# A change to a kernel

A Trainium2 kernel in Tile. Each change is traced through the code before it is run; then its result is given, and at the end why.

## The inputs

From the reference program:

~~~python
kernel_name = 'mk_adj_resnorm_d4_adj_64_d46c98'
~~~

The reference program's inputs, by name, type and shape:

~~~text
x: float32 [3327, 64]
adj: float32 [3327, 3327]
L0_gnn_W: float32 [64, 128]
L1_gnn_weight: float32 [64, 64]
L1_gnn_bias: float32 [64]
L2_gnn_W: float32 [128, 64]
L2_gnn_b: float32 [64]
L3_gnn_weight: float32 [64, 64]
L3_gnn_bias: float32 [64]
~~~

## The kernel

This version passes the check below. Parts that the changes do not touch are left out, as marked.

~~~python
from contextlib import ExitStack
import concourse.bass as bass
import concourse.tile as tile
from concourse import mybir
from concourse._compat import with_exitstack
from concourse.masks import make_identity
FP = mybir.dt.float32
BF = mybir.dt.bfloat16
I32 = mybir.dt.int32
U16 = mybir.dt.uint16
U8 = mybir.dt.uint8
AF = mybir.ActivationFunctionType
ALU = mybir.AluOpType
AX = mybir.AxisListType
PSUM = bass.MemoryType.PSUM
N = 3327
P = 128
NB = 26
NP = NB * P
D = 64
CH = 832
HC = CH // 2
NCH = NP // CH
ORDER = (0, 3, 1, 2)
GROUPS = {0: (0, 6), 3: (20, 26), 1: (6, 13), 2: (13, 20)}
ORDER2 = (2, 3, 1, 0)
GROUPS2 = {2: (13, 19), 3: (19, 26), 1: (7, 13), 0: (0, 7)}
GB = 7
PAIRS = [0, 1, 2, 3, 4, 5, 10, 11, 12, 6, 7, 8, 9]
EARLY = 9
LN_EPS = 1e-5
MIN_NORM = 1e-15
MAP_MIN = 1e-15
TANH_CLIP = 1.0 - 1e-5
N0 = 0.25
C1, C2, C3 = 0.666678, 0.39892487, 0.31451103
LN_SHIFT = 40
RSQRT_MAGIC = 1597463007.0
S_FAR = 60.0
F3 = -0.40563387
FD = -1.39663527
FB = 0.04357218
FG = 1.76325574
NEAR_SS = S_FAR * LN_EPS / (1.0 - S_FAR / D) if S_FAR < D else 1e30
MAX_NEIGH = 100
LATE_RANKS = 3
LATE_LAG = 2
# ... lines 48 to 56 left out
LATE_AT = 3
L3_ENGINES = "VSVVS"
BITS_AHEAD = 9
L3_FIRST = "VVSVSS"
L3_MADE = (6, 6, 7, 8, 9, 11, 13)
L3_LATER = 12
AHEAD3 = (4, 5)
L3_AMONG = {2: (1, 3, 5, 7, 9, 11, 12), 3: range(13)}
L3_LEFT = 16
L3_BESIDE = 12
LAST_PAIR = 3
# ... lines 68 to 82 left out
):
    nc = tc.nc
    const = ctx.enter_context(tc.tile_pool(name="const", bufs=1))
    nodes = ctx.enter_context(tc.tile_pool(name="nodes", bufs=1))
    small = ctx.enter_context(tc.tile_pool(name="small", bufs=2))
    adjp = ctx.enter_context(tc.tile_pool(name="adjp", bufs=4))
    yp = ctx.enter_context(tc.tile_pool(name="yp", bufs=2))
    w0 = const.tile([D, 2, D], FP, name="w0")
    nc.scalar.dma_start(out=w0, in_=w0t.rearrange("(t k) f -> k t f", t=2))
    ident = const.tile([P, P], FP, name="ident")
    make_identity(nc, ident)
    basis = const.tile([D, D], FP, name="basis")
# ... lines 95 to 101 left out
    def issue_after(ins, other):
        tc.add_manual_dep(
            ins.ins, other.ins.name,
            mybir.DependencyInfo(mybir.DependencyClass.NoSync, mybir.DependencyReason.DATA),
            reason="order",
        )
    def turn(t, dst, behind=None):
        m = const.tile([P, 2], FP, name="turn_m", bufs=2)[0 : t.shape[0], :]
        issued = nc.vector.tensor_reduce(m[:, 0:1], t, axis=AX.X, op=ALU.add)
        if behind is not None:
            issue_after(issued, behind)
        nc.vector.scalar_tensor_tensor(
            m[:, 1:2], m[:, 0:1], -0.125, t[:, 0:1], op0=ALU.mult, op1=ALU.add
        )
        nc.vector.tensor_scalar(m[:, 1:2], m[:, 1:2], 1.0 / 7, None, op0=ALU.mult)
        nc.vector.tensor_scalar(dst[:, 1:D], t[:, 1:D], m[:, 1:2], None, op0=ALU.add)
        return nc.vector.tensor_scalar(dst[:, 0:1], m[:, 0:1], 0.125, None, op0=ALU.mult)
    nc.vector.tensor_add(w0[:, 0, :], w0[:, 0, :], ident[0:D, 0:D])
    w0r = const.tile([D, 2, D], FP, name="w0r")
    for k in range(2):
        turned = turn(w0[:, k, :], w0r[:, k, :])
    w1s = const.tile([D, D], FP, name="w1s")
    w2s = const.tile([D, 2, D], FP, name="w2s")
    w3s = const.tile([D, D], FP, name="w3s")
    b2s = const.tile([1, D], FP, name="b2s")
    bias = {name: const.tile([P, 1, D], FP, name=f"bias_{name}") for name in ("b1", "b3")}
    def load_weights():
        nc.sync.dma_start(out=w1s, in_=w1)
        nc.sync.dma_start(out=w2s, in_=w2.rearrange("(t k) f -> k t f", t=2))
        nc.sync.dma_start(out=w3s, in_=w3)
        nc.sync.dma_start(out=b2s, in_=b2.partition_broadcast(1))
        nc.sync.dma_start(out=bias["b1"][:, 0, :], in_=b1.partition_broadcast(P))
        nc.sync.dma_start(out=bias["b3"][:, 0, :], in_=b3.partition_broadcast(P))
    sign = const.tile([P, 1], FP, name="sign")
# ... lines 136 to 138 left out
    exp_bias = const.tile([P, 1], FP, name="exp_bias")
    nc.gpsimd.memset(exp_bias, 0.5 * LN_SHIFT * 0.6931471805599453)
    ln_eps = const.tile([P, 1], FP, name="ln_eps")
    nc.gpsimd.memset(ln_eps, LN_EPS)
    far_bias = const.tile([P, 1], FP, name="far_bias")
    nc.gpsimd.memset(far_bias, FB - 0.5)
    tri = const.tile([P, P], BF, name="tri")
# ... lines 146 to 155 left out
    minus = const.tile([P, P], BF, name="minus")
    nc.gpsimd.memset(minus, -1.0)
    minus_last = const.tile([P, 1], FP, name="minus_last")
    last_bias = const.tile([P, 1], FP, name="last_bias")
# ... lines 160 to 165 left out
    nothing = const.tile([P, 1], FP, name="nothing")
    deg = const.tile([P, NB], FP, name="deg")
    ones = const.tile([P, 1], FP, name="ones")
    nc.gpsimd.memset(ones, 1.0)
    real = const.tile([P, NB], FP, name="real")
# ... lines 171 to 175 left out
    near = const.tile([P, NB], FP, name="near_nodes")
    n_near = const.tile([1, 1], I32, name="n_near")
    om = const.tile([P, NB], FP, name="om")
    scale1 = const.tile([P, NB], FP, name="scale1")
    scale2 = const.tile([P, NB], FP, name="scale2")
    w1r = const.tile([D, D], FP, name="w1r")
    wl1 = const.tile([P, D + 2], FP, name="wl1")
    wl2 = const.tile([P, 2 * D], FP, name="wl2")
    nc.gpsimd.memset(wl1, 0.0)
    nc.gpsimd.memset(wl2, 0.0)
    rank = nodes.tile([P, NCH - 1, NB, CH], U8, name="rank")
    xr = nodes.tile([P, NB, D], FP, name="xr")
    nc.gpsimd.memset(xr[:, :, 0:1], 0.0)
    sums = nodes.tile([P, NP], FP, name="sums")
    xu = nodes.tile([P, NB, D + 2], FP, name="xu")
    uw = nodes.tile([P, 2, NP], FP, name="uw")
    ut, wt = uw[:, 0, :], uw[:, 1, :]
    twice = nodes.tile([P, GB, 2, D], FP, name="twice")
    last_a = nodes.tile([P, CH], FP, name="last_a")
    last_more = nodes.tile([P, CH], U8, name="last_more")
    y_last = nodes.tile([P, GB, D], FP, name="y_last")
    ss_last = nodes.tile([P, GB], FP, name="ss_last")
# ... lines 198 to 200 left out
    def load_adj(c, jp, t=None):
        if isinstance(t, list):
            for k in range(2):
                nc.sync.dma_start(out=t[k], in_=adjt[c, 2 * jp + k])
            return t
        if t is None:
            t = adjp.tile([P, 2, CH], FP, name="adj", tag="adj")
        nc.sync.dma_start(out=t, in_=adjt[c, 2 * jp : 2 * jp + 2].rearrange("b p i -> p b i"))
        return t
    class Banks:
        def __init__(self, stack, name):
            self.pool = stack.enter_context(tc.tile_pool(name=name, bufs=1, space=PSUM))
            self.turns = [0, 1, 2]
        def pair(self, which=None):
            if which is None:
                which = self.turns.pop(0)
                self.turns.append(which)
            return self.pool.tile([P, 2, 512], FP, name=f"two{which}", tag=f"two{which}")
        def short(self):
            which = self.turns.pop(0)
            self.turns.insert(1, which)
            return self.pair(which)
        def one(self, which):
            return self.pool.tile([P, 512], FP, name=f"one{which}", tag=f"one{which}")
    def per_block(t, nb, width):
        if len(t.shape) == 3:
            t = t.rearrange("p t c -> p (t c)")
        return t[:, 0 : nb * width].rearrange("p (b f) -> p b f", f=width)
    def col(t, nb, width=D):
        return t[:, 0:nb].unsqueeze(2).to_broadcast([P, nb, width])
    def blocks_of(c, groups=GROUPS):
        return (*groups[c], groups[c][1] - groups[c][0])
    class Work:
        def __init__(self, nb, bank=None):
            self.nb, self.bank, self.tiles = nb, bank, {}
        def __call__(self, name):
            in_psum = ("root", "ss", "s", "a")
            if self.bank is None or name not in in_psum:
                if name not in self.tiles:
                    self.tiles[name] = small.tile([P, GB], FP, name=name, tag=name)
                return self.tiles[name][:, 0 : self.nb]
            k = GB * (D + in_psum.index(name))
            return self.bank[:, k : k + self.nb]
    def root_steps(v, work, result="root"):
        y, h = work("root"), work("part")
        r = y if result == "root" else work(result)
# ... lines 247 to 249 left out
        for step in range(3):
# ... lines 251 to 256 left out
            )
    def rsqrt(v, work, result="root"):
        y, h = work("root"), work("part")
        nc.vector.tensor_scalar(
            y.bitcast(I32), v.bitcast(I32), -0.5, RSQRT_MAGIC, op0=ALU.mult, op1=ALU.add
        )
        nc.vector.tensor_mul(h, v, y)
        nc.vector.tensor_mul(h, h, y)
        nc.vector.scalar_tensor_tensor(h, h, -10.0 / 3, h, op0=ALU.add, op1=ALU.mult)
        nc.vector.scalar_tensor_tensor(y, h, 5.0, y, op0=ALU.add, op1=ALU.mult)
        nc.vector.scalar_tensor_tensor(h, v, -27.0 / 1024, y, op0=ALU.mult, op1=ALU.mult)
        nc.vector.tensor_mul(h, h, y)
        r = y if result == "root" else work(result)
        nc.vector.scalar_tensor_tensor(r, h, 9.0 / 16, y, op0=ALU.add, op1=ALU.mult)
        return r
    def all_of(steps):
        while True:
            try:
                next(steps)
            except StopIteration as end:
                return end.value
    def step(steps, behind):
        issued = next(steps, None)
        if issued is None:
            return False
        if behind is not None:
            for ins in issued if isinstance(issued, list) else [issued]:
                issue_after(ins, behind)
        return True
    def sum_of_squares(y, nb, s, alone=False, sq=None, made=None):
        width = y.shape[2]
        if sq is None:
            sq = small.tile([P, GB, D], FP, name="sq", tag="sq", bufs=1)
        if alone:
            nc.vector.tensor_mul(sq[:, 0:nb, 0:width], y, y)
        else:
            squares = nc.scalar.activation(sq[:, 0:nb, 0:width], y, AF.Square)
            if made is not None:
                made.append(squares)
        return nc.vector.tensor_reduce(s, sq[:, 0:nb, 0:width], axis=AX.X, op=ALU.add)
    def variance(s, work):
        v = work("var")
        return v, nc.vector.tensor_scalar(v, s, 1.0 / D, LN_EPS, op0=ALU.mult, op1=ALU.add)
    def deviation(s, work):
        return rsqrt(variance(s, work)[0], work)
    def table_root(s, work, behind=None):
        y, h = work("root"), work("part")
        issued = nc.scalar.activation(y, s, AF.Abs_reciprocal_sqrt, bias=ln_eps, scale=1.0 / D)
        if behind is not None:
            issue_after(issued, behind)
        nc.vector.scalar_tensor_tensor(h, s, D * LN_EPS, y, op0=ALU.add, op1=ALU.mult)
        nc.vector.tensor_mul(h, h, y)
        nc.vector.scalar_tensor_tensor(y, h, -3.0 * D, y, op0=ALU.add, op1=ALU.mult)
        return y
    def table_norm(s, work):
        y, h = work("root"), work("part")
        nc.scalar.activation(y, s, AF.Abs_reciprocal_sqrt)
        nc.vector.tensor_mul(h, s, y)
        nc.vector.tensor_mul(h, h, y)
        nc.vector.scalar_tensor_tensor(h, h, -10.0 / 3, h, op0=ALU.add, op1=ALU.mult)
        nc.vector.scalar_tensor_tensor(y, h, 5.0, y, op0=ALU.add, op1=ALU.mult)
        return y
    def node_tile(name):
        return yp.tile([P, GB, D], FP, name=name, tag="y")
    def keep_sums(c, acc, row, both=False):
        for h in range(2):
            issued = (nc.vector.tensor_copy if both and h == 0 else nc.scalar.copy)(
                sums[row : row + D, bass.ds(c * CH + h * HC, HC)], acc[h * D : (h + 1) * D, 0:HC]
            )
            if h == 0:
                first = issued
        return first
    def halves(t):
        return t.rearrange("p (h c) -> p h c", h=2)
    def aggregate_pair(acc, x, a2, jp, first, last, behind=None):
        for k in (1, 0):
            a = a2[k] if isinstance(a2, list) else a2[:, k, :]
            for h in range(2):
                issued = nc.tensor.matmul(
                    acc[h * D : (h + 1) * D, 0:HC], lhsT=x[:, 2 * jp + k, 0:D],
                    rhs=a[:, bass.ts(h, HC)],
                    start=(first and k == 1), stop=(last and k == 0),
                )
                if behind is not None:
                    issue_after(issued, behind)
        return issued
    class Ranks:
        def __init__(self, rank, mp, masked):
            self.rank, self.mp, self.masked, self.after = rank, mp, masked, None
        def mask(self, jp, a2):
            mask = self.mp.tile([P, 2, CH], U16, name="mask", tag="m16").bitcast(BF)
            if isinstance(a2, list):
                for k, a in enumerate(a2):
                    issued = nc.vector.tensor_scalar(
                        mask[:, k, :], a, 0.0, None, op0=ALU.not_equal
                    )
            else:
                issued = nc.vector.tensor_scalar(mask, a2, 0.0, None, op0=ALU.not_equal)
            self.masked.append([self, jp, mask, False])
            carry(self.masked)
            return issued
    class Places:
        def __init__(self, banks):
            self.banks, self.turn = banks, 0
        def zero(self):
            t = self.free()
            self.turn = 2 - self.turn
            return t
        def one(self):
            return self.banks.pair(1)
        def free(self):
            return self.banks.pair(self.turn)
    def carry(masked):
        if not masked or masked[0][3]:
            return
        ranks, _, mask, _ = masked[0]
        masked[0][3] = True
        if ranks.after is not None:
            last = mask[P - 32 : P, 1, :]
            ranks.carried = nc.vector.scalar_tensor_tensor(
                halves(last), ranks.after[P - 32 : P, :, 0:HC], minus_last[P - 32 : P, :],
                halves(last), op0=ALU.mult, op1=ALU.add,
            )
    def count(masked, places, left=0, behind=None):
        issued = None
        while len(masked) > left:
# ... lines 383 to 415 left out
    def sums0(c, bank):
        b0, b1_, nb = blocks_of(c)
        last = c == ORDER[-1]
# ... lines 419 to 424 left out
        rd = small.tile([P, GB], FP, name="rd", tag="rd")
# ... lines 426 to 430 left out
        ss = ss_last[:, 0:nb] if last else Work(nb)("ss")
# ... lines 432 to 435 left out
        one, two = scale1[:, b0:b1_], scale2[:, b0:b1_]
# ... lines 437 to 440 left out
        return y, ss
    def features0(c, y, ss, work, aside=False):
        b0, b1_, nb = blocks_of(c)
        half, s, inverse, a = work("vn"), work("s"), work("var"), work("a")
# ... lines 445 to 473 left out
    def finish0(c, bank):
        y, ss = yield from sums0(c, bank)
        yield from features0(c, y, ss, Work(blocks_of(c)[2]), True)
    def transposes0(c, place, behind=None, aside=False, k0=0, k1=GB):
        b0, _, nb = blocks_of(c)
        k1 = min(k1, nb)
# ... lines 480 to 489 left out
    with ExitStack() as l0s:
        banks = Banks(l0s, "l0psum")
        l0 = l0s.enter_context(tc.tile_pool(name="l0", bufs=1))
        mp = l0s.enter_context(tc.tile_pool(name="l0m", bufs=L0_SPILL + 3))
        places = Places(banks)
        x0w = l0.tile([P, NB, D], FP, name="x0w")
# ... lines 496 to 509 left out
        def later_weights(behind):
            w1h = const.tile([D, D], FP, name="w1h")
            turn(w1s, w1h, behind)
            b1s = const.tile([P, D], FP, name="b1s")
# ... lines 514 to 533 left out
            for t in (w3s, bias["b3"][:, 0, :]):
                mean = const.tile([P, 1], FP, name="mean")[0 : t.shape[0], :]
# ... lines 536 to 538 left out
        def load_xt(cols):
            nc.sync.dma_start(out=ut[0:D, cols], in_=xt[:, cols])
# ... lines 541 to 545 left out
        masked, issued, counted, side = [], None, None, None
# ... lines 547 to 589 left out
        nearest = small.tile([P, 1], FP, name="nearest", tag="nearest")
# ... lines 591 to 594 left out
    def adj_pairs(there):
        for c in ORDER:
            for jp in PAIRS:
                yield c, jp, there.pop(0) if there else load_adj(c, jp)
    def finish1(c, y, work):
        in_steps = c != ORDER[-1]
        b0, b1_, nb = blocks_of(c)
        ss, v, vn = work("ss"), work("var"), work("vn")
# ... lines 603 to 614 left out
        v, _ = variance(ss, work)
# ... lines 616 to 619 left out
    def layer1_far(banks):
        with tc.tile_pool(name="l1w", bufs=1) as wp:
            def tile_p():
                return wp.tile([P, CH], FP, name="p", tag="p", bufs=4)
            def tile_s():
                return wp.tile([P, CH], FP, name="s", tag="s", bufs=L1_AHEAD + 3)
            def far_v(c, jb, after):
                v = banks.pair()
                for h in range(2):
                    rows = slice(h * D, (h + 1) * D)
                    issued = nc.tensor.matmul(
                        v[:, h, 0:HC], lhsT=wt[rows, bass.ts(jb, P)],
                        rhs=ut[rows, bass.ds(c * CH + h * HC, HC)], start=True, stop=True,
                    )
                    if after is not None:
                        issue_after(issued, after)
                return v[:, :, 0:HC], issued
            def far_factors(v, a, engine):
                p = tile_p()
                issued = nc.vector.scalar_tensor_tensor(
# ... lines 640 to 644 left out
                    def last():
                        return nc.vector.scalar_tensor_tensor(
                            halves(s), v, FG, halves(p), op0=ALU.add, op1=ALU.mult
                        )
# ... lines 649 to 653 left out
            def far_aggregate(jb, s, acc, first, last, after):
                for h in range(2):
                    issued = nc.tensor.matmul(
                        acc[h * D : (h + 1) * D, 0:HC], lhsT=xu[:, jb, 0:D],
                        rhs=s[:, bass.ts(h, HC)], start=first, stop=last,
                    )
                    if after is not None and h == 0:
                        issue_after(issued, after)
                return issued
            def keep1(c, acc):
                keep_sums(c, acc, D)
                last = c == ORDER[-1]
                for h in range(2) if last else range(1):
                    cols = bass.ds(c * CH + h * HC, HC) if last else bass.ts(c, CH)
                    (nc.vector if last else nc.gpsimd).tensor_mul(
                        sums[0:D, cols], sums[D : 2 * D, cols], ut[D : 2 * D, cols]
                    )
            def own1(c, bank, ks, after):
                b0, b1_, nb = blocks_of(c)
                for k in ks:
                    if k < nb:
                        issued = nc.tensor.matmul(
                            per_block(bank, nb, D)[:, k, :], lhsT=ut[0:D, bass.ts(b0 + k, P)],
                            rhs=w1r, start=True, stop=True,
                        )
                        issue_after(issued, after)
            def epilogue1(c, bank, which, after=None):
# ... lines 681 to 690 left out
                u = small.tile([P, GB], FP, name="u1", tag="u1")
# ... lines 692 to 694 left out
                z = wp.tile([P, GB, D], FP, name="z1", tag="z")[:, 0:nb, :]
# ... lines 696 to 710 left out
            pairs = adj_pairs(first_pairs)
            waiting, last, side, total, summed, kept = [], None, None, NCH * NB, None, {}
            for start in range(0, total + L1_AHEAD, L1_GROUP):
                group = range(start, start + L1_GROUP)
# ... lines 715 to 726 left out
                for i in group:
                    p_issued, next_last = None, None
                    if made:
# ... lines 730 to 732 left out
                        s, next_last, p_issued = far_factors(v, a, engine)
                        waiting.append((jb, s))
                    if last is not None:
                        issued = last()
# ... lines 737 to 761 left out
                for i in group:
# ... lines 763 to 765 left out
                    if j == 0:
                        acc = banks.one(n % 2)
                    summed = far_aggregate(*waiting.pop(0), acc, j == 0, j == NB - 1, v_issued)
                    if j == NB - 1:
                        keep1(ORDER[n], acc)
# ... lines 771 to 776 left out
    def layer1_near():
# ... lines 778 to 780 left out
        with tc.tile_pool(name="l1", bufs=1) as l1, tc.tile_pool(
            name="l1w", bufs=2
        ) as wp, tc.tile_pool(name="l1y", bufs=1) as yp, tc.tile_pool(
            name="l1pair", bufs=2, space=PSUM
        ) as pp, tc.tile_pool(name="l1acc", bufs=1, space=PSUM) as accp, tc.tile_pool(
            name="l1ep", bufs=2, space=PSUM
        ) as epp:
            xn = xu
            lden = l1.tile([D + 2, NP], FP, name="lden")
            rhs1, ld2 = ut[0 : D + 2, :], wt[0 : D + 2, :]
            for c in ORDER:
# ... lines 792 to 794 left out
                s = small.tile([P, GB], FP, name="s", tag="s")
# ... lines 796 to 800 left out
                xb = yp.tile([P, GB, D + 2], FP, name="xb", tag="m1")
# ... lines 802 to 804 left out
                for k0 in range(0, nb, 4):
                    kn = min(4, nb - k0)
                    cols = bass.ds((b0 + k0) * P, kn * P)
                    t1 = epp.tile([P, 512], FP, name="t1", tag="ep")
                    t2 = epp.tile([P, 512], FP, name="t2", tag="ep")
# ... lines 810 to 818 left out
            def pair_norms(c, jb, h):
                den = wp.tile([P, HC], FP, name="den", tag="den")
                d2 = wp.tile([P, HC], FP, name="d2", tag="d2")
                cols = bass.ds(c * CH + h * HC, HC)
                pd = pp.tile([P, 512], FP, name="pd", tag="pd")
                pn = pp.tile([P, 512], FP, name="pn", tag="pn")
# ... lines 825 to 832 left out
                p = wp.tile([P, HC], FP, name="p", tag="p")
                nc.gpsimd.tensor_mul(p, d2, den)
                q = wp.tile([P, HC], FP, name="q", tag="q")
                nc.scalar.activation(q, p, AF.Ln, scale=float(2.0**LN_SHIFT))
                return den, d2, p, q
            def pair_factors(den, d2, p, q):
                nc.scalar.activation(q, q, AF.Exp, bias=exp_bias, scale=-0.5)
                t = wp.tile([P, HC], FP, name="t", tag="t")
                nc.scalar.activation(t, q, AF.Square)
                nc.vector.tensor_mul(t, t, p)
                nc.vector.scalar_tensor_tensor(q, t, -3.0, q, op0=ALU.add, op1=ALU.mult)
                nc.vector.scalar_tensor_tensor(d2, d2, -0.5, q, op0=ALU.mult, op1=ALU.mult)
                nc.vector.tensor_scalar_min(den, d2, TANH_CLIP)
                return den, q, p, t
            def aggregate(jb, h, n, q, p, t, a, acc, first, last):
# ... lines 848 to 850 left out
                z = wp.tile([P, HC], FP, name="z", tag="z", bufs=1)
                nc.scalar.activation(z, n, AF.Square)
                s = wp.tile([P, HC], FP, name="s", tag="s")
# ... lines 854 to 857 left out
                near = wp.tile([P, HC], U8, name="near", tag="near")
# ... lines 859 to 865 left out
            def epilogue1(c):
# ... lines 867 to 870 left out
                pm = epp.tile([P, 512], FP, name="pm", tag="ep")
# ... lines 872 to 876 left out
                m = yp.tile([P, GB, D + 2], FP, name="m1", tag="m1")[:, 0:nb, :]
                nc.scalar.copy(m, pm)
                u = small.tile([P, GB], FP, name="u1", tag="u1")
                xm = small.tile([P, GB], FP, name="xm", tag="xm")
# ... lines 881 to 892 left out
                aggt = yp.tile([D, GB * P], FP, name="aggt", tag="xm")
                for k0 in range(0, nb, 4):
                    kn = min(4, nb - k0)
                    pt = epp.tile([P, 512], FP, name="pt", tag="ep")
# ... lines 897 to 899 left out
                pv = per_block(epp.tile([P, 512], FP, name="pv", tag="ep"), nb, D)
# ... lines 901 to 909 left out
            for c in ORDER:
                acc = accp.tile([P, 2, 512], FP, name="acc1", tag="acc")
# ... lines 912 to 931 left out
    def half_of(t, k):
        return t[:, bass.ts(k, 2 * CH)].rearrange("p (b i) -> p b i", b=2)
    def load_ahead2(more):
        def load(k, t):
            return load_adj(ORDER2[0], PAIRS[k], t)
        loaded = [load(k, half_of(*t)) for k, t in enumerate(((ut, 0), (wt, 0), (wt, 1)))]
        yield loaded
        places = [[more(2 * i + k) for k in range(2)] for i in range(4)]
        loaded += [load(3 + k, t) for k, t in enumerate((*places, half_of(ut, 1)))]
        yield
        loaded.append(load(8, half_of(ut, 0)))
    def begin2(banks, loading, loaded, behind):
        next(loading)
        acc = banks.pair(banks.turns[0])[:, 0, :]
        rows = last_rows([(c, rank[:, c]) for c in ORDER2 if c != LATE_RANKS])
        next(rows)
        for i in range(EARLY):
            aggregate_pair(acc, xr, loaded[i], PAIRS[i], i == 0, False, behind)
            if i == 0:
                all_of(loading)
        return acc, rows
    def layers_2_and_3(banks, acc, done, rows, there):
        with tc.tile_pool(name="l2m", bufs=10) as mp, tc.tile_pool(name="late", bufs=1) as late:
            parts = late.tile([P, NB, 3 * D], BF, name="parts")
            def prologue2(c, behind):
                b0, b1_, nb = blocks_of(c, GROUPS2)
                cols = bass.ds(b0 * P, nb * P)
                pt = banks.pair(2).rearrange("p t c -> p (t c)")
                for k in range(nb):
                    issued = nc.tensor.transpose(pt[0:D, bass.ts(k, P)], xr[:, b0 + k, :], ident)
                    issue_after(issued, behind)
                nc.scalar.copy(sums[0:D, cols], pt[0:D, 0 : nb * P])
                nc.gpsimd.memset(sums[0:1, cols], 1.0)
                x2 = twice[:, 0:nb, 0, :]
                m = small.tile([P, GB], FP, name="x2_m", tag="x2_m")
                xs = xr[:, b0:b1_, 1:D]
                issued = nc.vector.tensor_reduce(m[:, 0:nb], xs, axis=AX.X, op=ALU.add)
                if c == ORDER2[0]:
                    issue_after(issued, done)
                nc.vector.tensor_scalar(x2[:, :, 0], m[:, 0:nb], 0.125, None, op0=ALU.mult)
                nc.vector.tensor_scalar(m[:, 0:nb], m[:, 0:nb], -1.0 / 56, None, op0=ALU.mult)
                issued = nc.vector.tensor_tensor(x2[:, :, 1:D], xs, col(m, nb, D - 1), op=ALU.add)
                return x2, issued
            def epilogue2(c, x2, behind=None):
# ... lines 976 to 990 left out
                m = small.tile([P, GB], FP, name="ln_m", tag="ln_m")
# ... lines 992 to 994 left out
                aside.tensor_tensor(y, y, col(m, nb), op=ALU.subtract)
                nc.vector.tensor_scalar_max(ss, ss, 1e-24)
                r, k = (rsqrt(ss, work), 1.0) if alone else (table_norm(ss, work), 0.375)
                nc.vector.scalar_tensor_tensor(y, y, k, col(r, nb), op0=ALU.mult, op1=ALU.mult)
                aside.tensor_add(y, y, x2)
                ss = work("ss")
                summed.append(sum_of_squares(y, nb, ss, alone))
                r, k = (deviation(ss, work), 1.0) if alone else (table_root(ss, work), -0.5 / D)
                left = node_tile("left")
                copy = nc.vector.tensor_copy if alone else nc.scalar.copy
                for k0, k1 in ((0, 3), (3, nb)) if alone else ((0, nb),):
                    xs = x3[:, b0 + k0 : b0 + k1, :]
                    first = nc.vector.scalar_tensor_tensor(
                        xs, y[:, k0:k1, :], k, col(r[:, k0:k1], k1 - k0), op0=ALU.mult, op1=ALU.mult
                    )
                    if k0 > 0:
                        issue_after(first, issued)
                    hi, mid, lo = (parts[:, b0 + k0 : b0 + k1, bass.ts(i, D)] for i in range(3))
                    copy(hi, xs)
                    nc.vector.tensor_sub(left[:, k0:k1, :], xs, hi)
                    nc.vector.tensor_copy(mid, left[:, k0:k1, :])
                    issued = nc.vector.tensor_sub(lo, left[:, k0:k1, :], mid)
                xs = x3[:, b0:b1_, :]
                aside.tensor_tensor(
                    xs, xs, bias["b3"].to_broadcast([P, nb, D]), op=ALU.add
                )
                return issued
            acc3, begun, bits_of, bits_made, ranks_of = {}, set(), {}, [], {}
            summed = []
            def expand(behind=None):
                k = len(bits_made)
                if k >= len(pieces):
                    return False
                bits_made.append(k)
                c, jp = pieces[k]
                bits = mp.tile([P, 2, CH], U16, name="bits", tag="m16")
                src = last_rank if c == LATE_RANKS else rank[:, c]
                src = src[:, 2 * jp : 2 * jp + 2, :]
                bits_of[k] = bits
                engine = L3_FIRST[k] if k < len(L3_FIRST) else L3_ENGINES[k % len(L3_ENGINES)]
                if k in beside:
                    engine = "S"
                if engine == "S":
                    issued = nc.scalar.mul(bits, src, 128.0)
                else:
                    issued = nc.vector.tensor_scalar(bits, src, 128.0, None, op0=ALU.mult)
                if behind is not None:
                    issue_after(issued, behind[engine])
                    behind[engine] = issued
                elif engine == "V" and L3_LATER <= k < L3_LATER + BITS_AHEAD:
                    issue_after(issued, summed[1])
                return True
            def piece(k, behind=None):
                if not acc3:
                    for which in range(2):
                        two = banks.pair(which)
                        for half in range(2):
                            acc3[ORDER2[which + 2 * half]] = two[:, half, :]
                    last = {"V": ranks_of[LATE_RANKS].carried, "S": ranks_of[LATE_RANKS].made}
                    for _ in L3_FIRST:
                        expand(last)
                    step(late_rows, last["V"])
                    all_of(late_rows)
                while len(bits_made) < (L3_MADE[k] if k < len(L3_MADE) else k + BITS_AHEAD + 1):
                    if not expand():
                        break
                c, jp = pieces[k]
                bits, last = bits_of.pop(k), jp == LAST_PAIR
                for b in range(2):
                    for part in range(3):
                        for h in range(2):
                            issued = nc.tensor.matmul(
                                acc3[c][h * D : (h + 1) * D, 0:HC],
                                lhsT=parts[:, 2 * jp + b, bass.ts(part, D)],
                                rhs=bits[:, b, bass.ts(h, HC)].bitcast(BF),
                                start=(c not in begun and b == 0 and part == 0),
                                stop=(last and b == 1 and part == 2),
                            )
                            if behind is not None:
                                issue_after(issued, behind)
                begun.add(c)
                return issued
            def epilogue3(b0, b1_, bank, behind, made):
                nb = b1_ - b0
                pt = per_block(bank, nb, D)
                for k in range(nb):
                    issued = nc.tensor.matmul(
                        pt[:, k, :], lhsT=sums[0:D, bass.ts(b0 + k, P)], rhs=w3s,
                        start=True, stop=True,
                    )
                    if behind is not None:
                        issue_after(issued, behind)
                y = node_tile("y3")[:, 0:nb, :]
                nc.vector.scalar_tensor_tensor(
                    y, pt, float(2.0 ** (127 - MAX_NEIGH)), x3[:, b0:b1_, :],
                    op0=ALU.mult, op1=ALU.add,
                )
                work = Work(nb)
                ss = work("ss")
                o = adjp.tile([P, 2, CH], FP, name="o", tag="adj").rearrange("p t c -> p (t c)")
                o = o[:, 0 : 2 * GB * D].rearrange("p (b f) -> p b f", f=D)
                sum_of_squares(y, nb, ss, sq=o[:, GB : 2 * GB, :], made=made)
                yield
                r, o = table_root(ss, work, made[-1]), o[:, 0:nb, :]
                nc.vector.scalar_tensor_tensor(
                    o, y, -0.5 / D, col(r, nb), op0=ALU.mult, op1=ALU.mult
                )
                full = min(b1_, N // P)
                nc.sync.dma_start(
                    out=out[b0 * P : full * P, :].rearrange("(c p) d -> p c d", p=P),
                    in_=o[:, 0 : full - b0, :],
                )
                if full < b1_:
                    nc.sync.dma_start(out=out[full * P : N, :], in_=o[0 : N - full * P, nb - 1, :])
            pieces = [(c, jp) for jp in (7, 8, 9, 10, 11, 12, 4, 5, 6) for c in ORDER2]
            behind = sum(map(len, L3_AMONG.values()))
            pieces[0:behind] = sorted(pieces[0:behind], key=lambda piece: piece[0] == LATE_RANKS)
            pieces += [(c, jp) for c in ORDER2 for jp in (0, 1, 2, LAST_PAIR)]
            left3 = len(pieces) - 4 * NCH
            beside = range(left3 - L3_LEFT + BITS_AHEAD, left3 - L3_LEFT + BITS_AHEAD + L3_BESIDE)
            ahead = [half_of(wt, k) for k in range(2)] + [
                [mp.tile([P, CH], FP, name="a1", tag="m16") for _ in range(2)] for _ in range(2)
# ... lines 1117 to 1121 left out
            for n, c in enumerate(ORDER2):
# ... lines 1123 to 1131 left out
                for i, jp in enumerate(order):
# ... lines 1133 to 1143 left out
                    if ranks:
                        mask = ranks.mask(jp, a2)
                        for k3 in AHEAD3 if i == NB // 2 - 1 else ():
                            t = [mp.tile([P, CH], FP, name="a1", tag="m16") for _ in range(2)]
# ... lines 1148 to 1168 left out
            for n in range(NCH + 1):
                for i in range(4):
                    if n < NCH:
                        issued = piece(k)
                        k += 1
                    if n > 0 and i == (1 if n < NCH else 0):
                        b0, b1_, nb = blocks_of(ORDER2[n - 1], GROUPS2)
                        halves3 = ((b0, b0 + 3), (b0 + 3, b1_)) if n == NCH else ((b0, b1_),)
                        made, ends = [], []
                        for half, blocks in enumerate(halves3):
                            ends.append(epilogue3(
                                *blocks, banks.one((n + half) % 2), issued if n < NCH else None, made
# ... lines 1181 to 1184 left out
                if n < NCH:
                    keep_sums(ORDER2[n], acc3[ORDER2[n]], 0, True)
    some_near = nc.values_load(n_near[0:1, 0:1], min_val=0, max_val=NP)
    with tc.If(some_near == 0) as cmp:
        with ExitStack() as arm:
            banks = Banks(arm, "psum_far")
            layers_2_and_3(banks, *layer1_far(banks))
    with cmp.Else():
        done = layer1_near()
        with ExitStack() as arm:
            banks = Banks(arm, "psum_near")
            with tc.tile_pool(name="l2a_near", bufs=8) as more:
                loading = load_ahead2(lambda k: more.tile([P, CH], FP, name="ahead", tag="ahead"))
                acc, rows = begin2(banks, loading, next(loading), None)
            layers_2_and_3(banks, acc, done, rows, {})
def kernel(**inputs):
# ... lines 1201 to 1206 left out
    adj = _np.asarray(inputs["adj"])
# ... lines 1208 to 1225 left out
    for name, a in given.items():
        a = _np.ascontiguousarray(a)
        arrays[f"in_{name}_dram"] = a
        args.append(
            nc.dram_tensor(
# ... lines 1231 to 1233 left out
    args.append(nc.dram_tensor("out_0_dram", (N, D), FP, kind="ExternalOutput").ap())
# ... lines 1235 to 1239 left out
~~~

## The check

Each version is built for the chip and then run in the instruction-level simulator with its race detector on. The run must end, and the outputs must be finite and agree with the reference within bounds. A version can fail by a data race, a semaphore race, a deadlock, NaN or inf, wrong values, a read of memory that it has not written, or a refusal by the build. The simulator fills memory that was never written with NaN and refuses most reads of bytes that still belong to an earlier tile. Tile gives a tile its slot at its first write; tiles of one tag take their slots in the order in which the code first writes them, while other ready work may be reordered; a deadlock over slots is found when the kernel is built.

## Change 1, to the kernel above

~~~diff
--- before.py
+++ after.py
@@ -6,6 +6,7 @@
 from concourse.masks import make_identity
 FP = mybir.dt.float32
 BF = mybir.dt.bfloat16
+FR = mybir.dt.float32r
 I32 = mybir.dt.int32
 U16 = mybir.dt.uint16
 U8 = mybir.dt.uint8
@@ -43,6 +44,7 @@
 FG = 1.76325574
 NEAR_SS = S_FAR * LN_EPS / (1.0 - S_FAR / D) if S_FAR < D else 1e30
 MAX_NEIGH = 100
+LN2 = 0.6931471805599453
 LATE_RANKS = 3
 LATE_LAG = 2
 L0_SPILL = 6
@@ -55,16 +57,16 @@
 EPILOGUE1_AT = 7
 OWN2_AT = 10
 LATE_AT = 3
-L3_ENGINES = "VSVVS"
-BITS_AHEAD = 9
-L3_FIRST = "VVSVSS"
-L3_MADE = (6, 6, 7, 8, 9, 11, 13)
-L3_LATER = 12
+ORDER3 = (2, 1, 0, 3)
+EARLY3 = (7, 8, 9, 10, 11, 12, 4, 5, 6)
+LATE3 = (0, 1, 2, 3)
 AHEAD3 = (4, 5)
-L3_AMONG = {2: (1, 3, 5, 7, 9, 11, 12), 3: range(13)}
-L3_LEFT = 16
-L3_BESIDE = 12
-LAST_PAIR = 3
+L3_AMONG = {2: (1, 3, 5, 7, 9, 11, 12), 3: (2, 3, 4, 5, 6, 7, 8, 9, 10, 11)}
+L3_ENGINES = "SGSGSSGSGSSGSGSGSG" + "SGSGSG" + "SSSGSSSGSSSG" + "SG" * 8
+L3_FIRST = 2
+L3_MADE = {0: 2, 1: 2, 2: 4}
+BITS_AHEAD = 2
+BITS_AHEAD_WIDE = 6
 @with_exitstack
 def four_gnn_layers_kernel(
     ctx: ExitStack,
@@ -122,13 +124,14 @@
         turned = turn(w0[:, k, :], w0r[:, k, :])
     w1s = const.tile([D, D], FP, name="w1s")
     w2s = const.tile([D, 2, D], FP, name="w2s")
-    w3s = const.tile([D, D], FP, name="w3s")
+    w3s = const.tile([P, D], FP, name="w3s")
     b2s = const.tile([1, D], FP, name="b2s")
     bias = {name: const.tile([P, 1, D], FP, name=f"bias_{name}") for name in ("b1", "b3")}
     def load_weights():
         nc.sync.dma_start(out=w1s, in_=w1)
         nc.sync.dma_start(out=w2s, in_=w2.rearrange("(t k) f -> k t f", t=2))
-        nc.sync.dma_start(out=w3s, in_=w3)
+        for h in range(2):
+            nc.sync.dma_start(out=w3s[h * D : (h + 1) * D, :], in_=w3)
         nc.sync.dma_start(out=b2s, in_=b2.partition_broadcast(1))
         nc.sync.dma_start(out=bias["b1"][:, 0, :], in_=b1.partition_broadcast(P))
         nc.sync.dma_start(out=bias["b3"][:, 0, :], in_=b3.partition_broadcast(P))
@@ -308,9 +311,20 @@
         nc.vector.tensor_mul(h, h, y)
         nc.vector.scalar_tensor_tensor(y, h, -3.0 * D, y, op0=ALU.add, op1=ALU.mult)
         return y
-    def table_norm(s, work):
+    def log_root(s, work, behind=None):
         y, h = work("root"), work("part")
-        nc.scalar.activation(y, s, AF.Abs_reciprocal_sqrt)
+        issued = nc.scalar.activation(h, s, AF.Ln, bias=ln_eps, scale=1.0 / D)
+        if behind is not None:
+            issue_after(issued, behind)
+        nc.scalar.activation(y, h, AF.Exp, scale=-0.5)
+        nc.vector.scalar_tensor_tensor(h, s, D * LN_EPS, y, op0=ALU.add, op1=ALU.mult)
+        nc.vector.tensor_mul(h, h, y)
+        nc.vector.scalar_tensor_tensor(y, h, -3.0 * D, y, op0=ALU.add, op1=ALU.mult)
+        return y
+    def log_norm(s, work):
+        y, h = work("root"), work("part")
+        nc.scalar.activation(h, s, AF.Ln)
+        nc.scalar.activation(y, h, AF.Exp, scale=-0.5)
         nc.vector.tensor_mul(h, s, y)
         nc.vector.tensor_mul(h, h, y)
         nc.vector.scalar_tensor_tensor(h, h, -10.0 / 3, h, op0=ALU.add, op1=ALU.mult)
@@ -951,8 +965,8 @@
                 all_of(loading)
         return acc, rows
     def layers_2_and_3(banks, acc, done, rows, there):
-        with tc.tile_pool(name="l2m", bufs=10) as mp, tc.tile_pool(name="late", bufs=1) as late:
-            parts = late.tile([P, NB, 3 * D], BF, name="parts")
+        with tc.tile_pool(name="l2m", bufs=9) as mp, tc.tile_pool(name="late", bufs=1) as late:
+            parts = late.tile([P, NB, 2 * D], FR, name="parts")
             def prologue2(c, behind):
                 b0, b1_, nb = blocks_of(c, GROUPS2)
                 cols = bass.ds(b0 * P, nb * P)
@@ -994,13 +1008,12 @@
                 aside = nc.vector if alone else nc.gpsimd
                 aside.tensor_tensor(y, y, col(m, nb), op=ALU.subtract)
                 nc.vector.tensor_scalar_max(ss, ss, 1e-24)
-                r, k = (rsqrt(ss, work), 1.0) if alone else (table_norm(ss, work), 0.375)
+                r, k = (rsqrt(ss, work), 1.0) if alone else (log_norm(ss, work), 0.375)
                 nc.vector.scalar_tensor_tensor(y, y, k, col(r, nb), op0=ALU.mult, op1=ALU.mult)
                 aside.tensor_add(y, y, x2)
                 ss = work("ss")
                 summed.append(sum_of_squares(y, nb, ss, alone))
-                r, k = (deviation(ss, work), 1.0) if alone else (table_root(ss, work), -0.5 / D)
-                left = node_tile("left")
+                r, k = (deviation(ss, work), 1.0) if alone else (log_root(ss, work), -0.5 / D)
                 copy = nc.vector.tensor_copy if alone else nc.scalar.copy
                 for k0, k1 in ((0, 3), (3, nb)) if alone else ((0, nb),):
                     xs = x3[:, b0 + k0 : b0 + k1, :]
@@ -1009,11 +1022,9 @@
                     )
                     if k0 > 0:
                         issue_after(first, issued)
-                    hi, mid, lo = (parts[:, b0 + k0 : b0 + k1, bass.ts(i, D)] for i in range(3))
+                    hi, lo = (parts[:, b0 + k0 : b0 + k1, bass.ts(i, D)] for i in range(2))
                     copy(hi, xs)
-                    nc.vector.tensor_sub(left[:, k0:k1, :], xs, hi)
-                    nc.vector.tensor_copy(mid, left[:, k0:k1, :])
-                    issued = nc.vector.tensor_sub(lo, left[:, k0:k1, :], mid)
+                    issued = nc.vector.tensor_sub(lo, xs, hi.bitcast(FP))
                 xs = x3[:, b0:b1_, :]
                 aside.tensor_tensor(
                     xs, xs, bias["b3"].to_broadcast([P, nb, D]), op=ALU.add
@@ -1027,59 +1038,78 @@
                     return False
                 bits_made.append(k)
                 c, jp = pieces[k]
-                bits = mp.tile([P, 2, CH], U16, name="bits", tag="m16")
                 src = last_rank if c == LATE_RANKS else rank[:, c]
                 src = src[:, 2 * jp : 2 * jp + 2, :]
-                bits_of[k] = bits
-                engine = L3_FIRST[k] if k < len(L3_FIRST) else L3_ENGINES[k % len(L3_ENGINES)]
-                if k in beside:
-                    engine = "S"
-                if engine == "S":
-                    issued = nc.scalar.mul(bits, src, 128.0)
+                engine = L3_ENGINES[k]
+                if engine == "G":
+                    exponents = mp.tile([P, 2, CH], U16, name="exponents", tag="m16")
+                    issued = nc.vector.tensor_scalar(exponents, src, 128.0, None, op0=ALU.mult)
+                    if behind is not None:
+                        issue_after(issued, behind[engine])
+                        behind[engine] = issued
+                if k >= wide and engine == "S":
+                    t = adjp.tile([P, 2, CH], FR, name="bits", tag="adj")
+                    made = [(t, slice(0, 2))]
+                    bits_of[k] = [t[:, b, :] for b in range(2)]
                 else:
-                    issued = nc.vector.tensor_scalar(bits, src, 128.0, None, op0=ALU.mult)
-                if behind is not None:
-                    issue_after(issued, behind[engine])
-                    behind[engine] = issued
-                elif engine == "V" and L3_LATER <= k < L3_LATER + BITS_AHEAD:
-                    issue_after(issued, summed[1])
+                    bits_of[k] = [mp.tile([P, CH], FR, name="bits", tag="m16") for _ in range(2)]
+                    made = [(t, b) for b, t in enumerate(bits_of[k])]
+                for t, b in made:
+                    if engine == "G":
+                        nc.gpsimd.tensor_copy(t, exponents[:, b, :].bitcast(BF))
+                    else:
+                        issued = nc.scalar.activation(
+                            t, src[:, b, :], AF.Exp, bias=-127.0 * LN2, scale=LN2
+                        )
+                        if behind is not None:
+                            issue_after(issued, behind[engine])
+                            behind[engine] = issued
                 return True
             def piece(k, behind=None):
                 if not acc3:
                     for which in range(2):
                         two = banks.pair(which)
-                        for half in range(2):
-                            acc3[ORDER2[which + 2 * half]] = two[:, half, :]
-                    last = {"V": ranks_of[LATE_RANKS].carried, "S": ranks_of[LATE_RANKS].made}
-                    for _ in L3_FIRST:
+                        acc3[ORDER3[which]] = [two[:, h, :] for h in range(2)]
+                    last = {"G": ranks_of[LATE_RANKS].carried, "S": ranks_of[LATE_RANKS].made}
+                    for _ in range(L3_FIRST):
                         expand(last)
-                    step(late_rows, last["V"])
+                    step(late_rows, last["G"])
                     all_of(late_rows)
-                while len(bits_made) < (L3_MADE[k] if k < len(L3_MADE) else k + BITS_AHEAD + 1):
+                while len(bits_made) < L3_MADE.get(
+                    k, k + 1 + (BITS_AHEAD_WIDE if k >= wide else BITS_AHEAD)
+                ):
                     if not expand():
                         break
                 c, jp = pieces[k]
-                bits, last = bits_of.pop(k), jp == LAST_PAIR
+                if c not in acc3:
+                    acc3[c] = [banks.one(h) for h in range(2)] if c == ORDER3[2] else [
+                        banks.pair(2)[:, h, :] for h in range(2)
+                    ]
+                bits, last = bits_of.pop(k), jp == LATE3[-1]
                 for b in range(2):
-                    for part in range(3):
-                        for h in range(2):
-                            issued = nc.tensor.matmul(
-                                acc3[c][h * D : (h + 1) * D, 0:HC],
-                                lhsT=parts[:, 2 * jp + b, bass.ts(part, D)],
-                                rhs=bits[:, b, bass.ts(h, HC)].bitcast(BF),
-                                start=(c not in begun and b == 0 and part == 0),
-                                stop=(last and b == 1 and part == 2),
-                            )
-                            if behind is not None:
-                                issue_after(issued, behind)
+                    for h in range(2):
+                        issued = nc.tensor.matmul(
+                            acc3[c][h][:, 0:HC],
+                            lhsT=parts[:, 2 * jp + b, :],
+                            rhs=bits[b][:, bass.ts(h, HC)],
+                            start=(c not in begun and b == 0),
+                            stop=(last and b == 1),
+                        )
+                        if behind is not None:
+                            issue_after(issued, behind)
                 begun.add(c)
                 return issued
+            def keep_sums3(c):
+                for h in range(2):
+                    (nc.scalar.copy if h else nc.vector.tensor_copy)(
+                        sums[:, bass.ds(c * CH + h * HC, HC)], acc3[c][h][:, 0:HC]
+                    )
             def epilogue3(b0, b1_, bank, behind, made):
                 nb = b1_ - b0
                 pt = per_block(bank, nb, D)
                 for k in range(nb):
                     issued = nc.tensor.matmul(
-                        pt[:, k, :], lhsT=sums[0:D, bass.ts(b0 + k, P)], rhs=w3s,
+                        pt[:, k, :], lhsT=sums[:, bass.ts(b0 + k, P)], rhs=w3s,
                         start=True, stop=True,
                     )
                     if behind is not None:
@@ -1095,7 +1125,7 @@
                 o = o[:, 0 : 2 * GB * D].rearrange("p (b f) -> p b f", f=D)
                 sum_of_squares(y, nb, ss, sq=o[:, GB : 2 * GB, :], made=made)
                 yield
-                r, o = table_root(ss, work, made[-1]), o[:, 0:nb, :]
+                r, o = log_root(ss, work, made[-1]), o[:, 0:nb, :]
                 nc.vector.scalar_tensor_tensor(
                     o, y, -0.5 / D, col(r, nb), op0=ALU.mult, op1=ALU.mult
                 )
@@ -1106,12 +1136,11 @@
                 )
                 if full < b1_:
                     nc.sync.dma_start(out=out[full * P : N, :], in_=o[0 : N - full * P, nb - 1, :])
-            pieces = [(c, jp) for jp in (7, 8, 9, 10, 11, 12, 4, 5, 6) for c in ORDER2]
-            behind = sum(map(len, L3_AMONG.values()))
-            pieces[0:behind] = sorted(pieces[0:behind], key=lambda piece: piece[0] == LATE_RANKS)
-            pieces += [(c, jp) for c in ORDER2 for jp in (0, 1, 2, LAST_PAIR)]
-            left3 = len(pieces) - 4 * NCH
-            beside = range(left3 - L3_LEFT + BITS_AHEAD, left3 - L3_LEFT + BITS_AHEAD + L3_BESIDE)
+            early, wide = ORDER3[0:2], sum(map(len, L3_AMONG.values()))
+            pieces = [(c, jp) for jp in EARLY3 for c in early]
+            pieces += [(c, jp) for c in ORDER3[2:] for jp in EARLY3]
+            left3 = len(pieces)
+            pieces += [(c, jp) for c in ORDER3 for jp in LATE3]
             ahead = [half_of(wt, k) for k in range(2)] + [
                 [mp.tile([P, CH], FP, name="a1", tag="m16") for _ in range(2)] for _ in range(2)
             ]
@@ -1167,23 +1196,24 @@
                 piece(k)
                 k += 1
             for n in range(NCH + 1):
-                for i in range(4):
+                for i in range(len(LATE3)):
                     if n < NCH:
                         issued = piece(k)
                         k += 1
                     if n > 0 and i == (1 if n < NCH else 0):
-                        b0, b1_, nb = blocks_of(ORDER2[n - 1], GROUPS2)
+                        c = ORDER3[n - 1]
+                        b0, b1_, nb = blocks_of(c, GROUPS2)
                         halves3 = ((b0, b0 + 3), (b0 + 3, b1_)) if n == NCH else ((b0, b1_),)
                         made, ends = [], []
                         for half, blocks in enumerate(halves3):
                             ends.append(epilogue3(
-                                *blocks, banks.one((n + half) % 2), issued if n < NCH else None, made
+                                *blocks, acc3[c][half], issued if n < NCH else None, made
                             ))
                             next(ends[-1])
                         for end in ends:
                             all_of(end)
                 if n < NCH:
-                    keep_sums(ORDER2[n], acc3[ORDER2[n]], 0, True)
+                    keep_sums3(ORDER3[n])
     some_near = nc.values_load(n_near[0:1, 0:1], min_val=0, max_val=NP)
     with tc.If(some_near == 0) as cmp:
         with ExitStack() as arm:
~~~

### Trace

**Step 1. Inventory, in diff order.**
- New names `FR`, `LN2`. `L3_LATER`, `L3_LEFT`, `L3_BESIDE`, `LAST_PAIR` go. New `ORDER3`, `EARLY3`, `LATE3`; `L3_AMONG` and `L3_ENGINES` get new values.
- `w3s` grows from [64,64] to [128,64], loaded by two DMAs.
- `table_norm` is replaced by `log_norm`; `log_root` is added (Ln, Exp).
- Pool `l2m` goes from 10 to 9 slots; `parts` becomes FR [P, 26, 128].
- `epilogue2` splits into hi and lo; tile `left` is gone.
- `expand` makes FR bits: Scalar Exp, or Vector exponents followed by a GpSimd copy; tags `m16` and `adj`.
- `piece` uses two banks per chunk, 128 output rows and a new PSUM assignment.
- `keep_sums3` is new; `epilogue3` reads all 128 rows of `sums` and writes into `acc3[c][half]`.
- New `pieces` list and new tail loop.

**Step 2. Engine string and piece count.** `EARLY3` has 9 pairs. Two early chunks give 18 pieces, the other two give 18, so `left3` = 36; the late part adds 16, so 52. `L3_ENGINES` has 18 + 6 + 12 + 16 = 52 characters, so `L3_ENGINES[k]` stays inside. `wide` = 7 + 10 = 17. All 13 pairs appear once per chunk: 7 to 12, 4 to 6, 0 to 3. The index closes on `if k >= len(pieces)`.

**Step 3. Space.** `parts` was 26*192*2 = 9984 bytes and is 26*128*4 = 13312, so +3328. One `m16` slot is 2*832*2 = 3328 bytes, and one is removed. An FR [P, 832] tile is also 3328 bytes, so the slot size holds. `w3s` keeps 256 bytes per partition, since allocation covers all partitions. A wide bits tile of 2*832*4 = 6656 bytes equals an `adj` slot. Net growth is zero.

**Step 4. Is w3s fully written before its reads?** `for h in range(2)` fills rows 0 to 63 and 64 to 127. In `later_weights`, `mean` is [P,1] sliced to `t.shape[0]`, now 128, which fits; the remaining centring lines are left out. With hi sums on rows 0 to 63 and lo sums on rows 64 to 127, a product against two copies of w3 gives hi·w3 + lo·w3, as needed.

**Step 5. The split and the weights.** `copy(hi, xs)` writes an FR tile, and `tensor_sub(lo, xs, hi.bitcast(FP))` writes the residue, also as FR, so both stationary halves are produced in the matmul's dtype. Bits were `rank * 128` viewed as bf16, which is 2^(rank-127). The Exp path gives exp(LN2*rank - 127*LN2), the same value up to rounding. At rank 0 the old word is 0 and the new one about 2^-127; after the 2^27 factor that is 2^-100, harmless. The GpSimd path copies exact powers of two, and its source and target are both SBUF. The Scalar path has a small Exp error; how FR rounds it the Trainium skill does not say, though a short mantissa rounded to nearest would restore the power.

**Step 6. Is a float bias legal in `bias=-127.0 * LN2`?** The printed code passes nonzero biases as tiles (`ln_eps`, `exp_bias`). The Trainium skill's "ScalarE: Activation LUTs" says scale and bias may be immediates or per-partition pointer operands, so the engine takes it. How the builder carries this number is not shown, and some risk stays.

**Step 7. PSUM banks.** `two0` to `two2` hold six banks and `one0`, `one1` two. First trip: `acc3[2]` takes both halves of pair 0 and `acc3[1]` pair 1, the same tags at the same moment as before. Piece 18 is (0, 7), so `one(0)` and `one(1)` are taken only then; piece 27 is (3, 7) and takes `pair(2)`. The 17 pieces inside layer 2 stay on pairs 0 and 1. Whether the last `epilogue2` asks for `two2` after piece 27 is left out.

Accumulation: each `acc3[c][h]` is a whole bank with one group, and `start` is true only at the chunk's first piece with b = 0. The page "PSUM — Partial Sum Buffer" says a first matmul clears the bits of its own bank and quadrants, so the two halves do not disturb one another. 416 columns are below 512.

**Step 8. Reusing the accumulator in epilogue3.** `keep_sums3(c)` reads both banks in code before `epilogue3` writes `acc3[c][0]`, so the write follows the reads by tracked dependence. The width is 7*64 = 448 columns, under 512. For n = 4, c = 3, halves (19,22) and (22,26) use banks [0] and [1] of pair 2, each drained earlier.

**Step 9. Are the sums columns there?** Chunk 2 covers blocks 13 to 19.5, chunk 1 6.5 to 13, chunk 0 0 to 6.5, chunk 3 19.5 to 26. Group (0,7) needs chunk 1's half of block 6; order 2,1,0,3 supplies it. Group (19,26) needs chunk 2's half of block 19, also earlier. In the last half, `full` = 25 and 127 rows of block 25 go out. All columns have their writers first.

**Step 10. Parts read before written?** Among n = 2, the pieces are (2,7), (1,7), (2,8), (1,8), (2,9), (1,9), (2,10); (2,9) at i = 9 reads block 19, chunk 3's parts. The old list needed it only at i = 12. Among n = 3, the sixth piece, index 12, is (2,4) at i = 7 and reads blocks 8 and 9, from chunk 1's `epilogue2`; the old list had no jp 4 there. Where that call sits in the loop is left out. This is an open exposure, not a shown fault.

**Step 11. Slot cycles.** Among layer 2, the first two expansions need 2 + 3 = 5 `m16` slots; four `a1` tiles beside them make exactly 9. Piece 2 expands two more, after matmuls of pieces 0 and 1, which do not need them. In the wide part, pieces 24 to 30 can hold six S tiles against four `adj` slots; the fifth first write waits for an older piece's matmuls, which depend on nothing newer. `o` comes after earlier bits, and no piece reads `o`. The `issue_after` edges in `expand` point from older instructions to newer ones on Vector and Scalar. No cycle appears.

**Step 12. Roots.** `log_norm` takes Ln of `ss`, clamped by `tensor_scalar_max(ss, ss, 1e-24)`; `log_root` adds `ln_eps`. No infinity arises, and the following steps refine y as before.

**Step 13. Weighing.** No printed line shows a certain fault. Ranked remaining risks: the float bias at build, then the earlier `parts` reads at n = 3, i = 7, then use of `two2` near piece 27. The riskiest new access is the `epilogue3` write into `acc3[c][half]`, closed by the preceding `keep_sums3(ORDER3[n])`. The forecast is that the version passes.

Verdict before the run: it passes the check (chance of passing: 64 in 100).

### Result

The version deadlocked.

~~~text
DeadlockException: Deadlock detected!
Tile two2_4131 (needed by I-4133, InstMatmult from kernel.py::1091) is waiting for a slot of tag 'two2' (without tag= or offset=, a tile's tag is its name) of pool 'psum_far' (bufs=1); all of that tag's slots are held by two2_4130.
Tile bits_4176 (needed by I-4178, InstTensorCopy from kernel.py::1059) is waiting for a slot of tag 'm16' of pool 'l2m' (bufs=9); all of that tag's slots are held by bits_4086, bits_4087, bits_4114, bits_4115, bits_4144, bits_4145, bits_4160, bits_4161, exponents_4174.
Tile bits_4128 (needed by I-4129, InstActivation from kernel.py::1061) is waiting for a slot of tag 'adj' of pool 'adjp' (bufs=4); all of that tag's slots are held by bits_4094, bits_4100, bits_4106, bits_4122.
If the tiles on a line above must be live at the same time, raise bufs= for their tag or give some of them another tag.
  line 1265, in kernel: with _tile.TileContext(nc) as tc:
~~~

## Trying a fix

The first line of the message names `two2_4131`, needed by matmul I-4133 and blocked by `two2_4130`; pool `psum_far` has bufs=1. At piece 27, chunk 3 is new to `acc3`, and the added comprehension `banks.pair(2)[:, h, :] for h in range(2)` calls `pair(2)` once per half. That makes two tiles where two banks of one tile were meant. The first cannot leave before chunk 3's last pieces and `keep_sums3`, yet piece 27 itself writes the second at h = 1. The other lines follow: `bits_4128` (piece 33) waits in `adj` for pieces 28, 29, 30 and 32, and `bits_4176` waits in `m16` behind bits of pieces 27, 31, 35 and 37, all unread because the matmuls stopped. One `pair(2)` call must serve both halves, as `two` does for pairs 0 and 1; more slots would exceed PSUM's eight banks.

~~~diff
--- before.py
+++ after.py
@@ -1083,7 +1083,9 @@
                 c, jp = pieces[k]
                 if c not in acc3:
-                    acc3[c] = [banks.one(h) for h in range(2)] if c == ORDER3[2] else [
-                        banks.pair(2)[:, h, :] for h in range(2)
-                    ]
+                    if c == ORDER3[2]:
+                        acc3[c] = [banks.one(h) for h in range(2)]
+                    else:
+                        two = banks.pair(2)
+                        acc3[c] = [two[:, h, :] for h in range(2)]
                 bits, last = bits_of.pop(k), jp == LATE3[-1]
                 for b in range(2):
~~~

Chunk 3 then holds one `two2` tile with two banks, so piece 27 can run both halves and the waiting `adj` and `m16` slots free in piece order. PSUM stays at eight banks and no SBUF is added. The build stopped before any value was computed, so a second fault may show: a later use of `two2` in left-out epilogue lines, the earlier reads of `parts`, or precision of the float32r split. These weigh less than the cure. Chance of passing: 77 in 100.

The patched version passed the check.

The pass confirms that the double `pair(2)` call was the fault and that the lines for `adj` and `m16` followed from it. The patch cures the fault and gives up nothing of the change; the patched version was not run on a chip. "all unread" is false: piece 27's h = 0 matmul can read `bits_4086`. The `m16` slots are also held by `exponents_4174`, piece 39's. No other printed place needs mending.

## Why change 1 failed

The stated rules decide the case: a tile takes its slot at its first write, and the tiles of one tag share `bufs` slots. `Banks.pair` makes a new tile at every call. Before the change, the lines that set up `acc3` called `two = banks.pair(which)` once for each pair and only then sliced it, so each pair's two banks were one tile with one slot.

On a chip. The build stops while the instructions are being ordered, so no program exists and nothing reaches a chip.

The trace in hindsight. Step 7 went wrong: "piece 27 is (3, 7) and takes `pair(2)`". It assumed one tile with two halves and never ran the comprehension by hand. `pair` ends in `return self.pool.tile(...)`, and a few lines above the changed code itself shows the safe form, `two = banks.pair(which)` and then `two[:, h, :]`.

Step 8 repeats the error with "banks [0] and [1] of pair 2": the halves belonged to two different tiles. In the patched version they are what the step says.

Step 11 counted the `m16` and `adj` slots and closed with "No cycle appears", leaving the `two2` tag out. Its wide-part argument holds only if piece 27 can finish.

Step 13 listed "use of `two2` near piece 27", but for an `epilogue2` request, not for the second call in the same expression. Its sentence "No printed line shows a certain fault" was false, because the comprehension is printed in the diff. Its other two risks, the float bias and the earlier `parts` reads, did not fail the patched version. The recounts of 52 pieces, `wide` = 17 and 5 + 4 = 9 slots agree with the code.

To carry over. When a change builds views of tiles in a comprehension or a loop, in any pool, count the calls that allocate: an allocating call inside it makes one tile per turn. Once a tag's `bufs` slots are all held, the next tile of the tag waits at its first write until an earlier one is finished with; with `bufs=1` the second tile already waits. It deadlocks when the earlier tile can be finished only after work that needs the waiting one.
